# A change to a kernel

A Trainium2 kernel in raw Bass. Each change is traced through the code before it is run; then its result is given, and at the end why.

## The inputs

From the reference program:

~~~python
kernel_name = 'mk_flamingo_gated_d4_seqx_r4_61c94e'
~~~

The reference program's inputs, by name, type and shape:

~~~text
x: float32 [2, 1024, 256]
ctx_1024: float32 [2, 154, 256]
mask_BxS2_bk0: bool [2, 154]
g_xattn: float32 [4]
g_ffn: float32 [4]
L0_xattn_w_q: float32 [256, 256]
L0_xattn_w_k: float32 [256, 256]
L0_xattn_w_v: float32 [256, 256]
L0_ffn_Wr: float32 [256, 8]
L0_ffn_W1: float32 [8, 256, 1024]
L0_ffn_b1: float32 [8, 1024]
L0_ffn_W2: float32 [8, 1024, 256]
L0_ffn_b2: float32 [8, 256]
L1_xattn_ln_x_g: float32 [256]
L1_xattn_ln_x_b: float32 [256]
L1_xattn_ln_l_g: float32 [256]
L1_xattn_ln_l_b: float32 [256]
L1_xattn_q_gamma: float32 [64]
L1_xattn_k_gamma: float32 [64]
L1_xattn_W_q: float32 [256, 256]
L1_xattn_W_kv: float32 [256, 512]
L1_xattn_W_out: float32 [256, 256]
L1_xattn_b_out: float32 [256]
L1_ffn_W1: float32 [8, 256, 512]
L1_ffn_b1: float32 [8, 512]
L1_ffn_W3: float32 [8, 256, 512]
L1_ffn_b3: float32 [8, 512]
L1_ffn_W2: float32 [8, 512, 256]
L1_ffn_b2: float32 [8, 256]
L1_ffn_Wg: float32 [256, 8]
L1_ffn_bg: float32 [8]
L1_ffn_Wf: float32 [256, 256]
L1_ffn_bf: float32 [256]
L2_xattn_w_sim: float32 [768]
L2_xattn_b_sim: float32 [1]
L2_xattn_W_qv: float32 [1024, 256]
L2_xattn_b_qv: float32 [256]
L2_ffn_gate_w: float32 [8, 256]
L2_ffn_gate_b: float32 [8]
L2_ffn_rms_w: float32 [8]
L2_ffn_w1: float32 [8, 256, 512]
L2_ffn_b1: float32 [8, 512]
L2_ffn_w2: float32 [8, 512, 256]
L2_ffn_b2: float32 [8, 256]
L3_xattn_ln_g: float32 [256]
L3_xattn_ln_b: float32 [256]
L3_xattn_Wq: float32 [256, 1024]
L3_xattn_Wkv: float32 [256, 2048]
L3_xattn_Wm: float32 [256, 1024]
L3_xattn_Wo: float32 [1024, 256]
L3_xattn_bo: float32 [256]
L3_ffn_wg: float32 [32, 256]
L3_ffn_w1: float32 [32, 256, 256]
L3_ffn_w2: float32 [32, 256, 256]
L3_ffn_w3: float32 [32, 256, 256]
L3_ffn_sw1: float32 [256, 256]
L3_ffn_sw2: float32 [256, 256]
L3_ffn_sw3: float32 [256, 256]
~~~

## The kernel

This version passes the check below. Parts that the changes do not touch are left out, as marked.

~~~python
from contextlib import ExitStack, contextmanager
import concourse.bass as bass
from concourse import mybir
F32 = mybir.dt.float32
F32R = mybir.dt.float32r
I32 = mybir.dt.int32
U32 = mybir.dt.uint32
ALU = mybir.AluOpType
ACT = mybir.ActivationFunctionType
AX = mybir.AxisListType
P = 128
BATCH, SEQ, D = 2, 1024, 256
TOKENS = BATCH * SEQ
TILES = TOKENS // P
BATCH_TILES = SEQ // P
DC = D // P
CTX = 154
CTX_REST = CTX - P
CHUNKS = ((0, P), (P, CTX_REST))
EPS = 1e-5
SLOTS = 4
TURN_BANKS = 2
class Steps:
    def __init__(self, engine, sem, first=0):
        self.engine, self.sem, self.first, self.n = engine, sem, first, 0
# ... lines 26 to 33 left out
def expert(weights, e):
    return weights[bass.ds(e, 1), :, :].rearrange("a r c -> (a r) c")
def column(tensor, c):
    return tensor[:, bass.ds(c, 1)]
# ... lines 38 to 40 left out
    v, half = scratch
# ... lines 42 to 44 left out
    for _ in range(3):
# ... lines 46 to 94 left out
def turn_act(act, chip, s, psum, scale=None, bias=None):
# ... lines 96 to 109 left out
    def __init__(self, sem, stage, keep=False):
        self.staged, self.turned, self.turned_read = sem(f"{stage}_staged"), sem(f"{stage}_turned"), sem(f"{stage}_turned_read")
        self.copied = sem(f"{stage}_copied") if keep else None
def scope(nc, stack, stage, clear=True):
    def sb(name, shape, dtype=F32):
        return stack.enter_context(nc.sbuf_tensor(f"{stage}_{name}", shape, dtype))
# ... lines 116 to 118 left out
    def sem(name):
        semaphores.append(nc.alloc_semaphore(name=f"{stage}_{name}"))
        return semaphores[-1]
# ... lines 122 to 130 left out
        sb, _, _ = scope(nc, stack, "chip", clear=False)
        self.x = sb("x", [P, TILES, D])
        self.xt = sb("xt", [P, DC, TOKENS])
# ... lines 134 to 140 left out
        self.xn = sb("xn", [P, TILES, D])
        self.before = sb("before", [P, P])
# ... lines 143 to 149 left out
        sb, psum, sem = scope(nc, stack, "setup")
# ... lines 151 to 153 left out
        block = stack.enter_context(nc.Block())
        @block.sync
        def _(sp):
            for b in range(BATCH):
                for c, (row, rows) in enumerate(CHUNKS):
                    sp.dma_start(chip.ctx[0:rows, b, c, :], I["ctx_1024"][b, row:row + rows, :]).then_inc(loaded, 16)
            sp.dma_start(chip.x[:], I["x"].rearrange("b (t p) d -> p (b t) d", p=P)).then_inc(loaded, 16)
            sp.dma_start(chip.gates[:, 0:4], I["g_xattn"].partition_broadcast(P)).then_inc(loaded, 16)
            sp.dma_start(chip.gates[:, 4:8], I["g_ffn"].partition_broadcast(P)).then_inc(loaded, 16)
        @block.gpsimd
        def _(pool):
            pool.memset(chip.ones[:], 1.0).then_inc(made, 1)
            pool.wait_ge(made, 1)
            pool.affine_select(out=chip.ident[:], in_=chip.ones[:], compare_op=ALU.is_equal, fill=0.0,
                               base=0, pattern=[[-1, P]], channel_multiplier=1).then_inc(ident_made, 1)
            pool.affine_select(out=chip.before[:], in_=chip.ones[:], compare_op=ALU.is_gt, fill=0.0,
                               base=0, pattern=[[1, P]], channel_multiplier=-1).then_inc(ident_made, 1)
        @block.tensor
        def _(pe):
            pe.wait_ge(ident_made, 1)
            pe.wait_ge(loaded, 7 * 16)
            for b in range(BATCH):
                for c, (row, rows) in enumerate(CHUNKS):
                    for d in range(DC):
                        ins = pe.transpose(turned[:, b * 2 + c, d * P:d * P + rows],
                                           chip.ctx[0:rows, b, c, d * P:(d + 1) * P], chip.ident[0:rows, 0:rows])
            ins.then_inc(ctx_turned, 1)
        @block.vector
        def _(dve):
            dve.wait_ge(ctx_turned, 1)
            for b in range(BATCH):
                for c, (row, rows) in enumerate(CHUNKS):
                    at = b * CTX + row
                    dve.tensor_copy(chip.ctxt[:, :, at:at + rows],
                                    turned[:, b * 2 + c, 0:D].rearrange("p (d r) -> p d r", d=DC)[:, :, 0:rows]
                                    ).then_inc(ctx_kept, 1)
        @block.scalar
        def _(act):
            act.wait_ge(loaded, 7 * 16)
            act.activation(chip.gates[:], chip.gates[:], ACT.Tanh).then_inc(tanh_done, 1)
def l0_attention(nc, chip, I):
    with ExitStack() as stack:
        sb, psum, sem = scope(nc, stack, "l0a")
# ... lines 197 to 200 left out
        xt = sb("xt", [P, 2, DC, P])
# ... lines 202 to 208 left out
        w_loaded, wv_turned, wv_kept, wqk_done, wqk_kept, keys_done, keys_kept = (sem(n) for n in (
            "w_loaded", "wv_turned", "wv_kept", "wqk_done", "wqk_kept", "keys_done", "keys_kept"))
# ... lines 211 to 214 left out
        block = stack.enter_context(nc.Block())
        @block.sync
        def _(sp):
            for w, name in ((wv, "L0_xattn_w_v"), (wk, "L0_xattn_w_k"), (wq, "L0_xattn_w_q")):
                sp.dma_start(w[:], I[name].rearrange("(c p) d -> p c d", p=P)).then_inc(w_loaded, 16)
# ... lines 220 to 270 left out
        def _(act):
            act.wait_ge(wqk_done, 1)
            act.copy(wqk_t[:], pb[:, :, 0:D]).then_inc(wqk_kept, 1)
            act.wait_ge(keys_done, 1)
            act.mul(keys[:], pc[:, :, 0:BATCH * CTX], D ** -0.5).then_inc(keys_kept, 1)
            with act.Fori(0, BATCH_TILES) as i:
                for u in range(BATCH):
                    act.wait_ge(turned, i * 2 + (u + 1))
                    act.copy(xt[:, u, :, :], pa[:, u, 0:D].rearrange("p (c t) -> p c t", c=DC)).then_inc(xt_kept, 1)
                for u in range(BATCH):
                    act.wait_ge(maxed, i * 2 + (u + 1))
                    act.activation(probs[:, u, :], pb[:, u, 0:CTX], ACT.Exp, bias=neg_max[:, u:u + 1],
                                   accum_out=total[:, u:u + 1]).then_inc(exped, 1)
# ... lines 284 to 359 left out
        yield engine.snap(g, min_val=1, max_val=max_tiles)
# ... lines 361 to 365 left out
def l0_ffn(nc, chip, I):
    E, F = 8, 1024
    FC = F // P
# ... lines 369 to 374 left out
    with ExitStack() as stack:
        sb, psum, sem = scope(nc, stack, "l0f")
        wr = sb("wr", [P, DC, E])
        w1, w2 = sb("w1", [P, 2, DC, F]), sb("w2", [P, 2, FC, D])
# ... lines 379 to 388 left out
        hidden, y_tile = sb("hidden", [P, FC, P]), sb("y_tile", [P, D])
# ... lines 390 to 393 left out
        p_y = psum("p_y", [P, 512])
        turn = TurnSemaphores(sem, "t", keep=True)
# ... lines 396 to 401 left out
        w_loaded = [sem("w_loaded0"), sem("w_loaded1")]
        block = stack.enter_context(nc.Block())
# ... lines 404 to 492 left out
        def _(act):
# ... lines 494 to 500 left out
            def run_expert(e, u, reload):
                with tiles_of_expert(act, tile_counts, e, g, MAX_TILES) as at:
                    act.wait_ge(y_done, at)
                    for f in range(FC):
                        act.wait_ge(h_done, at * FC + (f // CB + 1) * CB)
                        act.activation(hidden[:, f, :], p_hidden[:, f // CB, (f % CB) * P:(f % CB + 1) * P], ACT.Gelu,
                                       bias=column(b1, e * FC + f)).then_inc(h_kept, 1)
# ... lines 508 to 559 left out
def l1_ffn(nc, chip, I):
    E, F, K = 8, 512, 2
    FC = F // P
# ... lines 563 to 566 left out
    with ExitStack() as stack:
        sb, psum, sem = scope(nc, stack, "l1f")
        wg, wf = sb("wg", [P, DC, E]), sb("wf", [P, DC, D])
        w1, w3, w2 = sb("w1", [P, 2, DC, F]), sb("w3", [P, 2, DC, F]), sb("w2", [P, 2, FC, D])
# ... lines 571 to 583 left out
        h3, h13, hidden, y_tile = sb("h3", [P, FC, P]), sb("h13", [P, FC, P]), sb("hidden", [P, FC, P]), sb("y_tile", [P, D])
# ... lines 585 to 588 left out
        p_h = psum("p_h", [P, 4, 512])
        p_y = psum("p_y", [P, 512])
        turn = TurnSemaphores(sem, "t", keep=True)
# ... lines 592 to 598 left out
        w_loaded = [sem("w_loaded0"), sem("w_loaded1")]
        gathered = [sem(f"gathered{q}") for q in range(TILES // 4)]
        block = stack.enter_context(nc.Block())
# ... lines 602 to 659 left out
        def _(pe):
# ... lines 661 to 683 left out
            with pe.Fori(0, E // 2) as i:
                for u in range(2):
                    pe.wait_ge(w_loaded[u], i * 48 + 48)
                    pe.sem_inc(passed, 1)
                    with tiles_of_expert(pe, tile_counts, i * 2 + u, g, MAX_TILES) as at:
# ... lines 689 to 700 left out
                        for f in range(FC):
                            pe.wait_ge(h_kept, at * 2 + (f // 2 + 1))
                            ins = pe.matmul(p_y[:, 0:D], hidden[:, f, :], w2[:, u, f, :], start=f == 0, stop=f == FC - 1)
                        ins.then_inc(y_done, 1)
            pe.wait_ge(b2_loaded, 48)
            for t in range(TILES):
# ... lines 707 to 718 left out
                pe.matmul(p_h[:, 2 + t % 2, 0:D], chip.ones[0:1, :], bf[:], start=False, stop=True).then_inc(out_done, 1)
        @block.scalar
        def _(act):
# ... lines 722 to 727 left out
            act.sem_inc(h_kept, 2)
            g = one_register(act, "l1f_act_g")
            def run_expert(e, u, reload):
                with tiles_of_expert(act, tile_counts, e, g, MAX_TILES) as at:
                    for half in range(2):
                        act.wait_ge(h_done, at * 4 + (2 * half + 1))
                        act.wait_ge(h13_kept, at * 4)
                        for f in (2 * half, 2 * half + 1):
                            act.activation(h3[:, f, :], p_h[:, 2 + half, (f % 2) * P:(f % 2 + 1) * P], ACT.Identity,
                                           bias=column(b13, e * FC + (E * FC + f))).then_inc(h3_kept, 1)
                    act.wait_ge(y_done, at)
                    for half in range(2):
                        act.wait_ge(h13_kept, at * 4 + (2 * half + 2))
                        act.activation(hidden[:, 2 * half:2 * half + 2, :], h13[:, 2 * half:2 * half + 2, :], ACT.Silu).then_inc(h_kept, 1)
                if reload:
                    done = act.snap(g, min_val=1, max_val=MAX_TILES + 1)
                    act.wait_ge(y_done, done)
# ... lines 745 to 750 left out
            for t in range(TILES):
# ... lines 752 to 754 left out
                act.copy(mixed_t[:, t % 4, :], p_h[:, t % 2, 0:D]).then_inc(mixed_kept, 1)
        @block.vector
        def _(dve):
# ... lines 758 to 760 left out
            dve.tensor_copy(b13[:], p_y[:, 0:2 * E * FC]).then_inc(b_kept, 1)
# ... lines 762 to 786 left out
            dve.sem_inc(y_kept, 1)
# ... lines 788 to 793 left out
            with dve.Fori(0, E) as e:
                with tiles_of_expert(dve, tile_counts, e, g, MAX_TILES) as at:
                    dve.wait_ge(h_kept, at * 2)
                    for half in range(2):
                        dve.wait_ge(h_done, at * 4 + (2 * half + 2))
                        for f in (2 * half, 2 * half + 1):
                            dve.wait_ge(h3_kept, at * 4 + (f + 1))
                            dve.scalar_tensor_tensor(h13[:, f, :], p_h[:, half, (f % 2) * P:(f % 2 + 1) * P],
                                                     column(b13, e * FC + f), h3[:, f, :], ALU.add, ALU.mult).then_inc(h13_kept, 1)
                    keep_turned(at + 1)
                    dve.wait_ge(y_done, at + 1)
                    dve.wait_ge(y_free, at)
                    dve.tensor_tensor(y_tile[:], p_y[:, 0:D], tile_of(b2, e), ALU.add).then_inc(y_kept, 1)
# ... lines 807 to 818 left out
def l2_attention(nc, chip, I):
    with ExitStack() as stack:
        sb, psum, sem = scope(nc, stack, "l2a")
# ... lines 822 to 826 left out
        xt, probs, probs_t = sb("xt", [P, 2, DC, P]), sb("probs", [P, 2, CTX]), sb("probs_t", [P, 2, 2, P])
# ... lines 828 to 840 left out
        block = stack.enter_context(nc.Block())
        @block.sync
        def _(sp):
            sp.dma_start(wsim_rows[:], I["L2_xattn_w_sim"].rearrange("(c p) -> c p", p=P)).then_inc(loaded, 16)
            sp.dma_start(b_sim[:], I["L2_xattn_b_sim"].rearrange("(a d) -> a d", a=1)).then_inc(loaded, 16)
            sp.dma_start(w[:], I["L2_xattn_W_qv"].rearrange("(k c p) d -> p k c d", k=4, p=P)).then_inc(w_loaded, 16)
            sp.dma_start(b_qv[:], I["L2_xattn_b_qv"].rearrange("(a d) -> a d", a=1)).then_inc(w_loaded, 16)
        @block.tensor
        def _(pe):
# ... lines 850 to 889 left out
            for b in range(BATCH):
                for c in range(DC):
                    for t in range(BATCH_TILES):
                        at = b * BATCH_TILES + t
                        ins = pe.matmul(pc[:, 1, b * DC + c:b * DC + c + 1], chip.xn[:, at, c * P:(c + 1) * P], attended[:, at:at + 1],
# ... lines 895 to 897 left out
            pe.wait_ge(w_loaded, 32)
            pe.wait_ge(xhq_kept, 2 * TILES + 1)
            for t in range(TILES):
                tokens = slice(t * P, (t + 1) * P)
                if t >= 2:
                    pe.wait_ge(added, t - 1)
                for c in range(DC):
                    pe.matmul(pd[:, t % 2, 0:D], chip.xt[:, c, tokens], w_hc[:, t // BATCH_TILES, c, :], start=c == 0, stop=False)
                    pe.matmul(pd[:, t % 2, 0:D], hq_t[:, c, tokens], w[:, 1, c, :], start=False, stop=False)
                    pe.matmul(pd[:, t % 2, 0:D], xhq_t[:, c, tokens], w[:, 2, c, :], start=False, stop=False)
                pe.matmul(pd[:, t % 2, 0:D], chip.ones[0:1, :], b_qv[:], start=False, stop=True).then_inc(out_done, 1)
        @block.scalar
        def _(act):
            with act.Fori(0, BATCH_TILES) as i:
                for u in range(BATCH):
                    act.wait_ge(turned, i * 2 + (u + 1))
                    act.wait_ge(xhq_kept, i * 4 + 1)
                    act.copy(xt[:, u, :, :], pa[:, u, 0:D].rearrange("p (c t) -> p c t", c=DC)).then_inc(xt_kept, 1)
                for u in range(BATCH):
                    act.wait_ge(maxed, i * 2 + (u + 1))
                    act.activation(probs[:, u, :], pb[:, u, 0:CTX], ACT.Exp, bias=column(neg_max, i + u * BATCH_TILES),
                                   accum_out=total[:, u:u + 1]).then_inc(exped, 1)
                for u in range(BATCH):
                    act.wait_ge(hq_done, i * 2 + (u + 1))
                    act.copy(hq_t[:, :, bass.ds((i + u * BATCH_TILES) * P, P)],
                             pd[:, u, 0:D].rearrange("p (c t) -> p c t", c=DC)).then_inc(hq_kept, 1)
            act.wait_ge(min_steps, 3)
            for b in range(BATCH):
                rows = slice(b * BATCH_TILES, (b + 1) * BATCH_TILES)
                act.activation(attended[:, rows], neg_max[:, rows], ACT.Exp, bias=shift[:, b:b + 1], scale=-1.0,
                               accum_out=sums[:, b:b + 1]).then_inc(exp_done, 1)
        @block.gpsimd
        def _(pool):
            pool.sem_inc(kept, 2)
            pool.sem_inc(xhq_kept, 1)
            with pool.Fori(0, BATCH_TILES) as i:
                for u in range(BATCH):
                    pool.wait_ge(staged, i * 2 + (u + 1))
                    pool.tensor_copy(tile_of(chip.xn, i + u * BATCH_TILES), chip.stage[:, u, :]).then_inc(kept, 1)
                for u in range(BATCH):
                    tokens = bass.ds((i + u * BATCH_TILES) * P, P)
                    pool.wait_ge(xt_kept, i * 2 + (u + 1))
                    pool.tensor_copy(chip.xt[:, :, tokens], xt[:, u, :, :]).then_inc(xhq_kept, 1)
                    pool.wait_ge(hq_kept, i * 2 + (u + 1))
                    pool.tensor_tensor(xhq_t[:, :, tokens], hq_t[:, :, tokens], xt[:, u, :, :], ALU.mult).then_inc(xhq_kept, 1)
        @block.vector
        def _(dve):
# ... lines 945 to 953 left out
            with dve.Fori(0, BATCH_TILES) as i:
                for u in range(BATCH):
                    t = i + u * BATCH_TILES
                    dve.wait_ge(kept, i * 2 + (u + 1))
                    dve.tensor_scalar(chip.stage[:, u, :], tile_of(chip.x, t), column(chip.mean, t),
                                      column(chip.inv_std, t), ALU.subtract, ALU.mult).then_inc(staged, 1)
                for u in range(BATCH):
                    dve.wait_ge(scored, i * 2 + (u + 1))
                    dve.tensor_reduce(column(neg_max, i + u * BATCH_TILES), pb[:, u, 0:CTX], AX.X, ALU.max, negate=True).then_inc(maxed, 1)
# ... lines 963 to 967 left out
                for u in range(BATCH):
                    dve.wait_ge(probs_turned, i * 2 + (u + 1))
                    for c, (row, rows) in enumerate(CHUNKS):
# ... lines 971 to 981 left out
            dve.wait_ge(w_loaded, 32)
# ... lines 983 to 989 left out
def l2_ffn(nc, chip, I):
    E, F = 8, 512
    FC = F // P
    BLOCK = 512
    BLOCKS = TOKENS // BLOCK
    with ExitStack() as stack:
# ... lines 996 to 1018 stand in the diff
            sp.dma_start(b1_rows[:], I["L2_ffn_b1"].rearrange("e (c p) -> (e c) p", p=P)).then_inc(loaded, 16)
            sp.dma_start(b2[:], I["L2_ffn_b2"]).then_inc(loaded, 16)
            sp.dma_start(gate_b[:], I["L2_ffn_gate_b"].partition_broadcast(P)).then_inc(loaded, 16)
            sp.dma_start(rms_w[:], I["L2_ffn_rms_w"].partition_broadcast(P)).then_inc(loaded, 16)
            for u in range(2):
# ... lines 1024 to 1031 stand in the diff
            for c in range(DC):
                pe.transpose(p_s[:, 0, c * E:(c + 1) * E], gate_rows[:, c * P:(c + 1) * P], chip.ident[0:E, 0:E])
            pe.transpose(p_s[:, 0, 32:32 + E * FC], b1_rows[:], chip.ident[0:E * FC, 0:E * FC])
# ... lines 1035 to 1080 stand in the diff
                act.copy(b1_pair[:], b1[:, bass.ds(i * (2 * FC), 2 * FC)]).then_inc(pair_kept, 1)
# ... lines 1082 to 1102 stand in the diff
                                   gate_b[:].unsqueeze(1).to_broadcast([P, TILES, E]), ALU.add))
            step(dve.tensor_tensor(squares[:], logits[:], logits[:], ALU.mult))
            step(dve.tensor_reduce(best[:], squares[:], AX.X, ALU.add))
            inverse_root(dve, step, root[:], best[:], 1.0 / E, 1.1920929e-07, (weight[:], other[:]))
            step(dve.tensor_tensor(logits[:], logits[:], spread(root[:], E), ALU.mult))
            step(dve.tensor_tensor(logits[:], logits[:], rms_w[:].unsqueeze(1).to_broadcast([P, TILES, E]), ALU.mult))
            step(dve.tensor_reduce(best[:], logits[:], AX.X, ALU.max))
# ... lines 1110 to 1122 stand in the diff
            step(dve.reciprocal(weight[:], weight[:]))
            step(dve.tensor_scalar(other[:], weight[:], 1e-6, None, ALU.add))
            step(dve.reciprocal(other[:], other[:]))
            step(dve.tensor_tensor(weight[:], weight[:], other[:], ALU.mult))
            step(dve.tensor_scalar(weight[:], weight[:], chip.gates[:, 6:7], None, ALU.mult))
            with dve.Fori(0, TILES // 4) as i:
                for u in range(4):
                    t = i * 4 + u
                    dve.scalar_tensor_tensor(tile_of(chip.x, t), tile_of(y, t), column(weight, t), tile_of(chip.x, t),
                                             ALU.mult, ALU.add).then_inc(added, 1)
HEAD = 64
KEYS = SEQ + CTX
KEY_CHUNKS = 10
BLOCK = 512
BLOCKS_PER_BATCH = SEQ // BLOCK
# ... lines 1138 to 1146 left out
def part_columns(part):
    if part == "kc":
        return slice(SEQ, KEYS)
    return slice(int(part[1]) * BLOCK, (int(part[1]) + 1) * BLOCK)
def head_rows(h):
    return (slice(0, HEAD), slice(HEAD, P)) if h == 0 else (slice(HEAD, P), slice(0, HEAD))
def extra_rows(h):
    return slice(HEAD, HEAD + 8) if h == 0 else slice(0, 8)
def second_rows(h):
    return slice(0, HEAD + 8) if h == 0 else slice(0, P)
# ... lines 1157 to 1167 left out
class Attention:
    def __init__(self, sb, psum, sem, projected, gate, out_t=None):
# ... lines 1170 to 1175 left out
        self.pt = sb("pt", [P, PT_SLOTS, BLOCK])
        self.maxima = sb("maxima", [P, 16])
        self.minus = sb("minus", [8, 8])
        self.out = sb("out", [P, 2, BLOCK])
        self.totals = sb("totals", [P, BLOCK // P])
        self.inverse = sb("inverse", [1, BLOCK])
        self.shared = sb("shared", [P, BLOCK])
# ... lines 1183 to 1190 left out
        self.spread_done, self.ot_done, self.passed = sem("spread_done"), sem("ot_done"), sem("passed")
# ... lines 1192 to 1198 left out
    def uses_before(self, unit):
        first, each = len(self.first_order), len(self.order)
        return unit * each + first, unit * (each // 2) + first // 2
# ... lines 1202 to 1213 left out
class Mask:
    def __init__(self, row, ones, columns):
        self.row, self.ones, self.columns = row, ones, columns
# ... lines 1217 to 1230 left out
def side_pe(pe, chip, a, uses, name, unit, u, project, group=None):
    bank = a.side[:, uses.bank(name), :]
# ... lines 1233 to 1237 left out
        ins = pe.transpose(bank[0:8, 0:P], a.maxima[:, h * 8:h * 8 + 8], chip.ident[:])
# ... lines 1239 to 1245 left out
        ins = pe.matmul(bank[:, 0:D], a.out_t[:, u, t * P:(t + 1) * P], project.w_out(unit, u, t), start=True, stop=True)
    else:
        ins = project.pe(pe, bank, name, unit, u)
# ... lines 1249 to 1251 left out
    hi, _ = head_rows(h)
# ... lines 1253 to 1258 left out
        at, end = c * BLOCK, min((c + 1) * BLOCK, KEYS)
        masked = mask is not None and c == 2
        ins = pe.matmul(a.s_bank[:, c, 0:end - at], lhs, a.k1[hi, u, h, at:end], start=True, stop=not masked)
# ... lines 1262 to 1267 left out
    at = {}
# ... lines 1269 to 1280 left out
        at[name] = 32 + j
    return at
def attention_pe(pe, chip, a, unit, u, uses, project, mask=None, following=True):
    slots = side_slots(bool(a.parts))
    pe.wait_ge(a.dup_kept, unit * 10 + 10)
    before = uses.read
    for bank in range(2):
# ... lines 1288 to 1296 left out
        ins = pe.matmul(a.o_bank[0:HEAD + 1, :], a.v[0:rows, u, c, h, :], a.pt[0:rows, n % PT_SLOTS, :],
                        start=c == 0, stop=c == KEY_CHUNKS - 1)
# ... lines 1299 to 1319 left out
def attention_act(act, a, unit, u, uses, scale, project, mask=None, following=True):
    slots = side_slots(bool(a.parts))
    for n in range(SLOTS_OF_UNIT):
# ... lines 1323 to 1328 left out
        bias = mask.columns[0:rows, u * 2 + c - 8:u * 2 + c - 7] if mask is not None and c >= 8 else 0.0
        act.activation(a.pt[0:rows, n % PT_SLOTS, :], a.st_bank[0:rows, n % 2, :], ACT.Exp, bias=bias, scale=scale).then_inc(a.exped, 1)
# ... lines 1331 to 1337 left out
def keep_group(act, a, unit, g):
    act.wait_ge(a.pv_done, unit * SLOTS_OF_UNIT + (10 * (g + 1) + PT_SLOTS))
    act.wait_ge(a.ot_done, number(unit, g))
    act.copy(a.out[0:HEAD + 1, g % 2, :], a.o_bank[0:HEAD + 1, :]).then_inc(a.o_kept, 1)
def keep_part_act(act, a, uses, name, unit, u):
    if name[0] in "no":
        return
    bank = a.side[:, uses.bank(name), :]
# ... lines 1346 to 1354 left out
    to, columns = (a.q1 if name[0] == "q" else a.k1), part_columns(name)
    for h in range(2):
        hi, _ = head_rows(h)
        act.copy(to[hi, u, h, columns], bank[hi, 0:columns.stop - columns.start]).then_inc(a.hi_kept, 1)
def keep_part_dve(dve, a, uses, name, unit, u):
    bank = a.side[:, uses.bank(name), :]
# ... lines 1361 to 1369 left out
    columns = part_columns(name)
# ... lines 1371 to 1375 left out
        ins = dve.tensor_tensor(out, bank[hi, 0:columns.stop - columns.start], source[hi, u, h, columns].bitcast(F32), ALU.subtract)
# ... lines 1377 to 1385 left out
def attention_dve(dve, chip, a, unit, u, uses, project, following=True):
# ... lines 1387 to 1427 left out
    b, (hi, _) = g // 2, head_rows(g % 2)
# ... lines 1429 to 1439 left out
def attention_sync(sp, a, unit, u, extra=None):
# ... lines 1441 to 1453 left out
        ins = act.copy(a.out[HEAD:HEAD + 1, 1, n * P:(n + 1) * P], chip.ones[HEAD:HEAD + 1, :])
# ... lines 1455 to 1465 left out
def double_parts(pool, a, unit, u):
    for j, name in enumerate(Q_PARTS):
        pool.wait_ge(a.hi_kept, unit * 10 + 2 * (j + 1))
        pool.sem_inc(a.passed, 1)
        columns = part_columns(name)
# ... lines 1471 to 1477 left out
def first_maxima_pe(pe, chip, a, project, mask=None):
# ... lines 1479 to 1510 left out
def l1_attention(nc, chip, I):
    PAIRS = 2
    INNER = 2 * HEAD * PAIRS
    HEADS = 2 * PAIRS
    CT = 2 * BATCH
    SCALE = HEAD ** -0.5
    OFF = 1e30
    with ExitStack() as kept_stack:
        sb, _, sem = scope(nc, kept_stack, "l1a")
# ... lines 1520 to 1527 left out
        with ExitStack() as stack:
            sb, psum, sem = scope(nc, stack, "l1p")
            w = sb("w", [P, DC, 3 * INNER])
            rows_in, columns = sb("rows_in", [10, P]), sb("columns", [P, 10])
# ... lines 1532 to 1536 left out
            sums, inv, half, value = (sb(n, [P, TILES + CT, 2 * HEADS]) for n in ("sums", "inv", "half", "value"))
            pq, pv, pt, pc = psum("pq", [P, 2, 512]), psum("pv", [P, 2, 512]), psum("pt", [P, 2, 512]), psum("pc", [P, 2, 512])
            turn = TurnSemaphores(sem, "t")
# ... lines 1540 to 1549 left out
            def _(sp):
                for k, name in enumerate(("ln_x_g", "ln_x_b", "ln_l_g", "ln_l_b")):
                    sp.dma_start(rows_in[2 * k:2 * k + 2, :], I["L1_xattn_" + name].rearrange("(c p) -> c p", p=P)).then_inc(loaded, 16)
                for k, name in enumerate(("q_gamma", "k_gamma")):
                    for h in range(2):
                        sp.dma_start(rows_in[8 + k:9 + k, h * HEAD:(h + 1) * HEAD],
                                     I["L1_xattn_" + name].rearrange("(a d) -> a d", a=1)).then_inc(loaded, 16)
                sp.dma_start(mask_bytes[:], I["mask_BxS2_bk0"].rearrange("b c -> (b c)").rearrange("(a d) -> a d", a=1)).then_inc(loaded, 16)
                sp.dma_start(gb[:], I["L1_xattn_b_out"].partition_broadcast(P)).then_inc(loaded, 16)
                sp.dma_start(w[:, :, 0:INNER], I["L1_xattn_W_q"].rearrange("(c p) n -> p c n", p=P)).then_inc(w_loaded, 16)
                sp.dma_start(w[:, :, INNER:3 * INNER], I["L1_xattn_W_kv"].rearrange("(c p) n -> p c n", p=P)).then_inc(w_loaded, 16)
                sp.dma_start(wo[:], I["L1_xattn_W_out"].rearrange("(c p) n -> p c n", p=P)).then_inc(wo_loaded, 16)
            LOADED = 10 * 16
            @block.gpsimd
            def _(pool):
                pool.memset(c_stats[:], 0.0).then_inc(made, 1)
                pool.memset(sums[:], 1.0).then_inc(made, 1)
                pool.memset(mask_ones[:].bitcast(F32), 1.0).then_inc(made, 1)
            @block.tensor
            def _(pe):
# ... lines 1570 to 1592 left out
                for t in range(TILES + CT):
# ... lines 1594 to 1597 left out
                    if t < TILES:
                        source, at, first = chip.xt, t * P, 0
                    else:
                        source, at, first = ctxn_t, (t - TILES) // 2 * CTX + CHUNKS[t % 2][0], INNER
# ... lines 1602 to 1617 left out
            def _(act):
# ... lines 1619 to 1626 left out
                for k in range(CT):
# ... lines 1628 to 1630 left out
                    for c in range(DC):
                        ins = act.activation(ctxn_t[:, c, at:at + rows], pt[:, k % 2, c * P:c * P + rows], ACT.Identity,
                                             bias=columns[:, 2 + c:3 + c], scale=columns[:, c:c + 1])
                    ins.then_inc(c_kept, 1)
                for t in range(TILES + CT):
                    rows, bank, first = tile_rows(t), t % 2, 0 if t < TILES else INNER
# ... lines 1637 to 1655 left out
            def _(dve):
# ... lines 1657 to 1674 left out
                for t in range(TILES + CT):
                    rows, first = tile_rows(t), 0 if t < TILES else INNER
# ... lines 1677 to 1686 left out
                for t in range(TILES + CT):
                    rows, first = tile_rows(t), 0 if t < TILES else INNER
                    part = qk[0:rows, t, first:2 * INNER].rearrange("p (h d) -> p h d", d=HEAD)
                    dve.tensor_tensor(part, part, spread(inv[0:rows, t, first // HEAD:2 * HEADS], HEAD), ALU.mult).then_inc(scaled, 1)
        with ExitStack() as stack:
# ... lines 1692 to 1697 left out
            def source_of(name, pair, b):
                columns = part_columns(name)
# ... lines 1700 to 1734 left out
            def _(pe):
                pe.sem_inc(a.pv_done, PT_SLOTS)
                pe.wait_ge(wo_loaded, 16)
                first_maxima_pe(pe, chip, a, project, mask)
                attention_units(pe, PAIRS, lambda unit, u, following: attention_pe(
                    pe, chip, a, unit, u, uses_of(unit, following), project, mask, following))
                last = BATCH * PAIRS - 1
                for name in LAST_OUT:
                    side_pe(pe, chip, a, a.epilogue(last), name, last, 1, project, number(last, 3))
            @block.scalar
            def _(act):
                attention_start_act(act, chip, a)
                for n in range(8):
                    keep_hi_act(act, 0, 0, n)
                attention_units(act, PAIRS, lambda unit, u, following: attention_act(
                    act, a, unit, u, uses_of(unit, following), SCALE, project, mask, following))
            @block.vector
            def _(dve):
                dve.wait_ge(a.prepared, PREPARED)
                for n in range(8):
                    keep_lo_dve(dve, 0, 0, n)
                dve.sem_inc(a.ot_done, 1)
                first_maxima_dve(dve, a)
                attention_units(dve, PAIRS, lambda unit, u, following: attention_dve(
                    dve, chip, a, unit, u, uses_of(unit, following), project, following))
                attention_end(None, dve, None, a, BATCH * PAIRS - 1)
                for name in LAST_OUT:
                    add_output(dve, chip, a, a.epilogue(BATCH * PAIRS - 1), name, 1)
            @block.gpsimd
            def _(pool):
                attention_prepare(pool, chip, a)
                pool.wait_ge(a.prepared, PREPARED)
                pool.sem_inc(a.spread_done, 1)
                double_parts(pool, a, 0, 0)
                attention_units(pool, PAIRS, lambda unit, u, following: attention_pool(pool, a, unit, u, following))
                attention_end(None, None, pool, a, BATCH * PAIRS - 1)
            @block.sync
            def _(sp):
                attention_units(sp, PAIRS, lambda unit, u, following: attention_sync(sp, a, unit, u))
                attention_end(sp, None, None, a, BATCH * PAIRS - 1)
def l3_attention(nc, chip, I):
    PAIRS = 8
    INNER = 2 * HEAD * PAIRS
    SCALE = HEAD ** -0.5
    with ExitStack() as stack:
        sb, psum, sem = scope(nc, stack, "l3a")
# ... lines 1781 to 1785 left out
        turn = TurnSemaphores(sem, "t")
        loaded, norm_steps, x_biased, gb_made, ln_turned, ln_kept, w_loaded, wo_loaded = (sem(n) for n in (
            "loaded", "norm_steps", "x_biased", "gb_made", "ln_turned", "ln_kept", "w_loaded", "wo_loaded"))
        block = stack.enter_context(nc.Block())
# ... lines 1790 to 1846 left out
        def _(pe):
            pe.sem_inc(a.pv_done, PT_SLOTS)
            pe.wait_ge(loaded, 48)
            pe.transpose(a.side[:, 0, 0:2 * DC], ln_rows[:], chip.ident[0:2 * DC, 0:2 * DC]).then_inc(ln_turned, 1)
            turn_pe(pe, chip, turn, a.st_bank)
            pe.wait_ge(turn.turned_read, TURN_BANKS + TILES)
            pe.wait_ge(wo_loaded, 16)
            first_maxima_pe(pe, chip, a, project)
            attention_units(pe, PAIRS, lambda unit, u, following: attention_pe(
                pe, chip, a, unit, u, (a.cycle if following else a.last)(unit), project, following=following))
            last = BATCH * PAIRS - 1
            for name in LAST_OUT:
                side_pe(pe, chip, a, a.epilogue(last), name, last, 1, project, number(last, 3))
        @block.scalar
        def _(act):
            attention_start_act(act, chip, a)
            act.wait_ge(ln_turned, 1)
            act.copy(ln[:], a.side[:, 0, 0:2 * DC]).then_inc(ln_kept, 1)
            act.wait_ge(ln_kept, 1)
            turn_act(act, chip, turn, a.st_bank, scale=ln[:, 0:DC], bias=ln[:, DC:2 * DC])
            for name in a.parts:
                keep_part_act(act, a, a.prologue, name, 0, 0)
            attention_units(act, PAIRS, lambda unit, u, following: attention_act(
                act, a, unit, u, (a.cycle if following else a.last)(unit), SCALE, project, following=following))
# ... lines 1871 to 1888 left out
        def _(pool):
            attention_prepare(pool, chip, a)
            pool.wait_ge(a.prepared, PREPARED)
            pool.sem_inc(a.spread_done, 1)
            double_parts(pool, a, 0, 0)
            attention_units(pool, PAIRS, lambda unit, u, following: attention_pool(pool, a, unit, u, following=following))
            attention_end(None, None, pool, a, BATCH * PAIRS - 1)
def l3_ffn(nc, chip, I):
    E, F, K = 32, 256, 4
    G, KEPT_GROUPS = 8, 4
    FC = F // P
    CAP = TOKENS * K * 5 // (E * 4)
# ... lines 1901 to 1908 left out
        sb, psum, sem = scope(nc, stack, "l3f")
        wg_rows, wg = sb("wg_rows", [E, D]), sb("wg", [P, DC, E])
        sw1, sw3, sw2 = sb("sw1", [P, DC, F]), sb("sw3", [P, DC, F]), sb("sw2", [P, FC, D])
        w1, w3, w2 = sb("w1", [P, 2, DC, F]), sb("w3", [P, 2, DC, F]), sb("w2", [P, 2, FC, D])
# ... lines 1913 to 1922 left out
        x_rows, xt = sb("x_rows", [P, 2, 3, D]), sb("xt", [P, 2, DC, CAP])
        silu, hidden, y_rows = sb("silu", [P, FC, CAP]), sb("hidden", [P, FC, CAP]), sb("y_rows", [P, 2, 3, D])
        fetched = [chip.xt[:].rearrange("p c (t d) -> p (c t) d", d=D)] + [sb(f"fetched{k}", [P, TILES, D]) for k in range(1, K)]
        p_xt, p_h, p_y = psum("p_xt", [P, DC, 512]), psum("p_h", [P, 4, 512]), psum("p_y", [P, 2, 512])
        turn = TurnSemaphores(sem, "t", keep=True)
# ... lines 1928 to 1933 left out
        w_loaded = [sem("w_loaded0"), sem("w_loaded1")]
# ... lines 1935 to 1937 left out
        block = stack.enter_context(nc.Block())
# ... lines 1939 to 1969 left out
            def run(e, u, i, more):
                if more:
                    sp.wait_ge(x_turned, e + 1)
                    load_rows(sp, e + 2, u)
                    sp.wait_ge(y_done, e * 3 + 4)
                    load_expert(sp, e + 2, u)
# ... lines 1976 to 1993 left out
            def run(e, u, i, more):
                pool.wait_ge(y_kept, e * 3 + 4)
                for dram, rows in slot_rows(slots_y, y_rows, e, u):
                    pool.dma_start(dram, rows).then_inc(y_stored[u], 16)
                pool.wait_ge(y_stored[u], i * 32 + 32)
                pool.sem_inc(y_free, 1)
# ... lines 2000 to 2083 left out
            def run(e, u, i, more):
                for f in range(FC):
                    act.wait_ge(h_done, e * FC + (f + 1))
                    act.wait_ge(h_kept, e * FC + 1)
                    act.activation(silu[:, f, :], p_h[:, f, 0:CAP], ACT.Silu).then_inc(silu_kept, 1)
# ... lines 2089 to 2181 left out
        _, _, sem = scope(nc, stack, "store")
        stored = sem("stored")
        block = stack.enter_context(nc.Block())
        @block.sync
        def _(sp):
            sp.dma_start(out.rearrange("b (t p) d -> p (b t) d", p=P), chip.x[:]).then_inc(stored, 16)
            sp.wait_ge(stored, 16)
def build(nc, I, out):
    with ExitStack() as stack:
        chip = Chip(nc, stack)
# ... lines 2192 to 2206 left out
    arrays, I = {}, {}
# ... lines 2208 to 2210 left out
        I[name] = nc.dram_tensor(f"in_{name}", a.shape, mybir.dt.from_np(a.dtype), kind="ExternalInput").ap()
# ... lines 2212 to 2215 left out
~~~

## The check

Each version is built for the chip and then run in the instruction-level simulator with its race detector on. The run must end, and the outputs must be finite and agree with the reference within bounds. A version can fail by a data race, a semaphore race, a deadlock, NaN or inf, wrong values, a read of memory that it has not written, or a refusal by the build. The simulator fills memory that was never written with NaN and refuses most reads of bytes that still belong to an earlier tile.

## Change 1, to the kernel above

~~~diff
--- before.py
+++ after.py
@@ -996,23 +996,31 @@
         sb, psum, sem = scope(nc, stack, "l2f")
         gate_rows, gate_w = sb("gate_rows", [E, D]), sb("gate_w", [P, DC, E])
         gate_b, rms_w = sb("gate_b", [P, E]), sb("rms_w", [P, E])
-        w1, w2 = sb("w1", [P, 2, DC, F]), sb("w2", [P, 2, FC, D])
+        w, w_hi, w_lo = sb("w", [P, 2, 2, DC * F]), sb("w_hi", [P, 2, 2, DC * F], F32R), sb("w_lo", [P, 2, 2, DC * F], F32R)
+        x_hi, x_lo = sb("x_hi", [P, DC, TOKENS], F32R), sb("x_lo", [P, DC, TOKENS], F32R)
         b1_rows, b1, b2 = sb("b1_rows", [E * FC, P]), sb("b1", [P, E * FC]), sb("b2", [E, D])
         b1_pair = sb("b1_pair", [P, 2 * FC])
         logits, squares = sb("logits", [P, TILES, E]), sb("squares", [P, TILES, E])
         best, root, weight, other = (sb(n, [P, TILES]) for n in ("best", "root", "weight", "other"))
-        hidden = sb("hidden", [P, 2, FC, BLOCK])
-        y = sb("y", [P, TILES, D])
+        hidden = sb("hidden", [P, FC, BLOCK])
+        hidden_hi, hidden_lo = sb("hidden_hi", [P, 2, FC, BLOCK], F32R), sb("hidden_lo", [P, 2, FC, BLOCK], F32R)
+        y = chip.xn
         p_h, p_y, p_s = psum("p_h", [P, FC, 512]), psum("p_y", [P, 2, 512]), psum("p_s", [P, 2, 512])
         turn = TurnSemaphores(sem, "t")
         (loaded, gate_turned, gate_kept, norm_steps, routed, squared, exped, route_steps, h_done, h_kept, pair_kept, y_done, y_kept, added) = (
             sem(n) for n in ("loaded", "gate_turned", "gate_kept", "norm_steps", "routed", "squared", "exped", "route_steps",
                              "h_done", "h_kept", "pair_kept", "y_done", "y_kept", "added"))
+        w_hi_made, w_lo_made, x_hi_made, x_lo_made, lo_made = (sem(n) for n in ("w_hi_made", "w_lo_made", "x_hi_made", "x_lo_made", "lo_made"))
         w_loaded = [sem("w_loaded0"), sem("w_loaded1")]
         block = stack.enter_context(nc.Block())
         def load_expert(engine, e, u):
-            engine.dma_start(w1[:, u, :, :], expert(I["L2_ffn_w1"], e).rearrange("(c p) f -> p c f", p=P)).then_inc(w_loaded[u], 16)
-            engine.dma_start(w2[:, u, :, :], expert(I["L2_ffn_w2"], e).rearrange("(c p) d -> p c d", p=P)).then_inc(w_loaded[u], 16)
+            for k, (name, width) in enumerate((("L2_ffn_w1", F), ("L2_ffn_w2", D))):
+                engine.dma_start(w[:, u, k, :].rearrange("p (c n) -> p c n", n=width),
+                                 expert(I[name], e).rearrange("(c p) n -> p c n", p=P)).then_inc(w_loaded[u], 16)
+        def pairs(engine, run):
+            with engine.Fori(0, E // 2 - 1) as i:
+                run(i, True)
+            run(E // 2 - 1, False)
         @block.sync
         def _(sp):
             sp.dma_start(gate_rows[:], I["L2_ffn_gate_w"]).then_inc(loaded, 16)
@@ -1024,8 +1032,16 @@
                 load_expert(sp, u, u)
             with sp.Fori(1, E // 2) as i:
                 for u in range(2):
-                    sp.wait_ge(y_done, i * (4 * BLOCKS) + (u + 1 - 2) * 2 * BLOCKS + 1)
+                    sp.wait_ge(w_lo_made, i * 2 + (u - 1))
                     load_expert(sp, i * 2 + u, u)
+        @block.gpsimd
+        def _(pool):
+            with pool.Fori(0, E // 2) as i:
+                for u in range(2):
+                    pool.wait_ge(w_loaded[u], i * 32 + 32)
+                    pool.wait_ge(y_done, i * (4 * BLOCKS) + (2 * u * BLOCKS + 1))
+                    pool.sem_inc(w_hi_made, 1)
+                    pool.tensor_copy(w_hi[:, u, :, :], w[:, u, :, :]).then_inc(w_hi_made, 1)
         @block.tensor
         def _(pe):
             pe.wait_ge(loaded, 80)
@@ -1035,46 +1051,59 @@
             pe.matmul(p_s[:, 0, 128:128 + D], chip.ones[0:E, :], b2[:], start=True, stop=True).then_inc(gate_turned, 1)
             turn_pe(pe, chip, turn, p_h)
             pe.wait_ge(gate_kept, 3)
-            pe.sem_inc(y_done, 1)
+            pe.sem_inc(y_done, 1 + 4 * BLOCKS)
             for t in range(TILES):
                 pe.wait_ge(turn.turned_read, TURN_BANKS + t + 1)
                 for c in range(DC):
                     ins = pe.matmul(p_s[:, 1, t * E:(t + 1) * E], chip.xt[:, c, t * P:(t + 1) * P], gate_w[:, c, :],
                                     start=c == 0, stop=c == DC - 1)
             ins.then_inc(routed, 1)
-            with pe.Fori(0, E // 2) as i:
+            def run(i, more):
+                first = more
                 def make_hidden(n):
                     u, b = n // BLOCKS, n % BLOCKS
                     at = i * (2 * BLOCKS) + n
                     if b == 0:
-                        pe.wait_ge(w_loaded[u], i * 32 + 32)
+                        pe.wait_ge(w_lo_made, i * 2 + (u + 1))
+                    if first:
+                        pe.wait_ge(x_lo_made, b + 1)
+                    tokens = slice(b * BLOCK, (b + 1) * BLOCK)
                     for f in range(FC):
                         pe.wait_ge(h_kept, at * FC + (f + 1))
                         for c in range(DC):
-                            ins = pe.matmul(p_h[:, f, :], w1[:, u, c, f * P:(f + 1) * P], chip.xt[:, c, b * BLOCK:(b + 1) * BLOCK],
-                                            start=c == 0, stop=c == DC - 1)
+                            columns = slice(c * F + f * P, c * F + (f + 1) * P)
+                            for part, (a, x) in enumerate(((w_hi, x_hi), (w_hi, x_lo), (w_lo, x_hi))):
+                                ins = pe.matmul(p_h[:, f, :], a[:, u, 0, columns], x[:, c, tokens],
+                                                start=c == 0 and part == 0, stop=c == DC - 1 and part == 2)
                         ins.then_inc(h_done, 1)
                 def multiply_out(n):
                     u, b = n // BLOCKS, n % BLOCKS
                     at = i * (2 * BLOCKS) + n
-                    pe.wait_ge(h_kept, at * FC + 2 * FC)
+                    pe.wait_ge(lo_made, at * FC + FC + FC)
                     for bank in range(2):
                         pe.wait_ge(y_kept, at * 2 + (bank + 1))
                         for half in range(2):
                             j = 2 * bank + half
                             for f in range(FC):
-                                ins = pe.matmul(p_y[:, bank, half * D:(half + 1) * D], hidden[:, n % 2, f, j * P:(j + 1) * P],
-                                                w2[:, u, f, :], start=f == 0, stop=f == FC - 1)
+                                for part, (h, a) in enumerate(((hidden_hi, w_hi), (hidden_hi, w_lo), (hidden_lo, w_hi))):
+                                    ins = pe.matmul(p_y[:, bank, half * D:(half + 1) * D], h[:, n % 2, f, j * P:(j + 1) * P],
+                                                    a[:, u, 1, f * D:(f + 1) * D], start=f == 0 and part == 0,
+                                                    stop=f == FC - 1 and part == 2)
                         ins.then_inc(y_done, 1)
                 make_hidden(0)
                 for n in range(2 * BLOCKS):
                     if n + 1 < 2 * BLOCKS:
                         make_hidden(n + 1)
                     multiply_out(n)
+            pairs(pe, run)
         @block.scalar
         def _(act):
             turn_act(act, chip, turn, p_h)
             act.wait_ge(gate_kept, 3)
+            for b in range(BLOCKS):
+                tokens = slice(b * BLOCK, (b + 1) * BLOCK)
+                act.wait_ge(turn.turned_read, TURN_BANKS + 4 * (b + 1))
+                act.copy(x_hi[:, :, tokens], chip.xt[:, :, tokens]).then_inc(x_hi_made, 1)
             act.sem_inc(h_kept, FC)
             with act.Fori(0, E // 2) as i:
                 act.wait_ge(h_kept, i * (2 * BLOCKS * FC) + FC)
@@ -1082,21 +1111,32 @@
                 act.wait_ge(pair_kept, i + 1)
                 for n in range(2 * BLOCKS):
                     at = i * (2 * BLOCKS) + n
-                    act.wait_ge(y_done, i * (4 * BLOCKS) + max(2 * (n - 1), 0) + 1)
+                    act.wait_ge(y_done, i * (4 * BLOCKS) + max(2 * (n - 1), 0) + (1 + 4 * BLOCKS))
                     for f in range(FC):
+                        bias = column(b1_pair, (n // BLOCKS) * FC + f)
+                        act.wait_ge(lo_made, at * FC + (f + 1))
                         act.wait_ge(h_done, at * FC + (f + 1))
-                        act.activation(hidden[:, n % 2, f, :], p_h[:, f, :], ACT.Gelu,
-                                       bias=column(b1_pair, (n // BLOCKS) * FC + f)).then_inc(h_kept, 1)
+                        act.activation(hidden_hi[:, n % 2, f, :], p_h[:, f, :], ACT.Gelu, bias=bias)
+                        act.activation(hidden[:, f, :], p_h[:, f, :], ACT.Gelu, bias=bias).then_inc(h_kept, 1)
             act.wait_ge(route_steps, 20)
             act.activation(logits[:], logits[:], ACT.Exp, scale=2.0).then_inc(exped, 1)
         @block.vector
         def _(dve):
+            def split_weights(e, u):
+                dve.wait_ge(w_hi_made, e * 2 + 2)
+                dve.tensor_tensor(w_lo[:, u, :, :], w[:, u, :, :], w_hi[:, u, :, :].bitcast(F32), ALU.subtract).then_inc(w_lo_made, 1)
             row_statistics(dve, chip, norm_steps, 0, chip.x)
             dve.wait_ge(gate_turned, 1)
             dve.tensor_copy(gate_w[:], p_s[:, 0, 0:DC * E].rearrange("p (c e) -> p c e", c=DC)).then_inc(gate_kept, 1)
             dve.tensor_copy(b1[:], p_s[:, 0, 32:32 + E * FC]).then_inc(gate_kept, 1)
             dve.tensor_copy(y[:], p_s[:, 0, 128:128 + D].unsqueeze(1).to_broadcast([P, TILES, D])).then_inc(gate_kept, 1)
             normalize_dve(dve, chip, turn, chip.x)
+            split_weights(0, 0)
+            for b in range(BLOCKS):
+                tokens = slice(b * BLOCK, (b + 1) * BLOCK)
+                dve.wait_ge(x_hi_made, b + 1)
+                dve.tensor_tensor(x_lo[:, :, tokens], chip.xt[:, :, tokens], x_hi[:, :, tokens].bitcast(F32), ALU.subtract
+                                  ).then_inc(x_lo_made, 1)
             dve.wait_ge(routed, 1)
             step = Steps(dve, route_steps)
             step(dve.tensor_tensor(logits[:], p_s[:, 1, 0:TILES * E].rearrange("p (t e) -> p t e", e=E),
@@ -1110,13 +1150,28 @@
             step(dve.tensor_tensor(logits[:], logits[:], spread(best[:], E), ALU.subtract))
             dve.sem_inc(route_steps, 1)
             dve.sem_inc(y_kept, 2)
-            with dve.Fori(0, E // 2) as i:
+            dve.sem_inc(lo_made, FC)
+            def add_up(i, n):
+                b = n % BLOCKS
+                for bank in range(2):
+                    dve.wait_ge(y_done, i * (4 * BLOCKS) + (2 * n + bank + 2 + 4 * BLOCKS))
+                    part = y[:, b * 4 + 2 * bank:b * 4 + 2 * bank + 2, :].rearrange("p t d -> p (t d)")
+                    dve.tensor_tensor(part, p_y[:, bank, :], part, ALU.add).then_inc(y_kept, 1)
+            def run(i, more):
                 for n in range(2 * BLOCKS):
-                    b = n % BLOCKS
-                    for bank in range(2):
-                        dve.wait_ge(y_done, i * (4 * BLOCKS) + (2 * n + bank + 2))
-                        part = y[:, b * 4 + 2 * bank:b * 4 + 2 * bank + 2, :].rearrange("p t d -> p (t d)")
-                        dve.tensor_tensor(part, p_y[:, bank, :], part, ALU.add).then_inc(y_kept, 1)
+                    at = i * (2 * BLOCKS) + n
+                    for f in range(FC):
+                        dve.wait_ge(h_kept, at * FC + (f + 1 + FC))
+                        dve.tensor_tensor(hidden_lo[:, n % 2, f, :], hidden[:, f, :], hidden_hi[:, n % 2, f, :].bitcast(F32),
+                                          ALU.subtract).then_inc(lo_made, 1)
+                    if n >= 1:
+                        add_up(i, n - 1)
+                    if n == 1:
+                        split_weights(i * 2 + 1, 1)
+                    if n == BLOCKS + 1 and more:
+                        split_weights(i * 2 + 2, 0)
+                add_up(i, 2 * BLOCKS - 1)
+            pairs(dve, run)
             dve.wait_ge(exped, 1)
             step = Steps(dve, route_steps, 20)
             step(dve.tensor_reduce(weight[:], logits[:], AX.X, ALU.add))
~~~

### Trace

1. Inventory, in diff order.
   - Allocations: `w1`/`w2` become `w`, `w_hi`, `w_lo`, each `[P, 2, 2, 1024]`. `x_hi`, `x_lo`, `hidden_hi`, `hidden_lo` are new, `hidden` loses its pair axis, `y` becomes `chip.xn`, and five semaphores are added.
   - `load_expert` fills `w[:, u, k, :]`; `pairs` peels the last pair.
   - SP: reload gate moves from `y_done` to `w_lo_made`.
   - Pool: new block that copies `w` into `w_hi`.
   - PE: `y_done` seed goes from 1 to `1 + 4 * BLOCKS`; three products per matmul; new waits on `w_lo_made`, `x_lo_made`, `lo_made`.
   - ACT: makes `x_hi`; writes `hidden_hi` and `hidden`; shifted `y_done` wait.
   - DVE: `split_weights`, `x_lo`, `hidden_lo`, `add_up`.

2. Constants: E=8, FC=4, BLOCKS=4, DC=2. One expert has 4 blocks, and `multiply_out` increments `y_done` by 2 per block, so 8 per expert and 16 per pair. The seed is 17. After expert e is finished, `y_done` is 17 + 8(e+1): 25 after expert 0, 33 after expert 1, 41 after expert 2, 81 after expert 7.

3. Operands. Each weight copy takes 2·2·1024·4 = 16 KiB per partition. The stage grows by about 72 KiB and its full total cannot be formed from the printed lines. w1 seen as (c n) is 2·512 = 1024 and w2 is 4·256 = 1024, so both fill slot k exactly. Pool touches only SBUF. `add_up` has one PSUM input, `p_y`. Each F32R operand is written under an F32R name before PE reads it, and the subtractions read the bitcast. No illegal operand appears.

4. `hidden` in one slot: does ACT overwrite block at−1 before DVE has read it? ACT waits `lo_made, at * FC + (f + 1)`. With the seed of 4, DVE's increment for (at−1, f) brings it to 4 + 4(at−1) + f + 1 = 4at + f + 1. Equal, so that closes. First trip: at=0, f=3 needs 4, which the seed gives.

5. `hidden_hi[:, n % 2]`: is PE finished with block n−2? ACT waits 16i + max(2(n−1), 0) + 17. Block n−2 of pair i ends at 17 + 16i + 2(n−1), equal for n ≥ 2. For n=0 the wait is 16i + 17, the end of the previous pair, which covers block 6 and block 7. The `hidden_hi` activation has no increment, but the next activation on the same FIFO engine has one; DVE and PE wait for that later completion. `hidden_lo[n % 2]` follows `add_up(i, n - 2)` on DVE, or the previous pair's end. Closed.

6. Could the loop lock? PE's `make_hidden(4)` needs `w_lo_made` = 2i + 2. DVE issues `split_weights(2i+1, 1)` at n=1, after `add_up(i, 0)`, and PE runs `make_hidden(1)` and `multiply_out(0)` before that, so progress exists. `make_hidden(0)` of the next pair needs 2i + 3, made by DVE at n=5. The final pair skips it by `more`. The last `add_up` needs 16i + 2·7 + 1 + 2 + 16 = 16i + 33, the pair's end. No cycle there.

7. `w_lo` overwrites. At n=5, `add_up(i, 4)` has waited for 17 + 16i + 10, so expert 2i, blocks 0 to 3, is finished before slot 0 is rewritten. At n=1, `add_up(i, 0)` shows the previous pair finished, so slot 1 is free. That half of the weights is ordered.

8. `w` overwrites. SP for expert 2i+u waits `w_lo_made, i * 2 + (u - 1)`: expert 2 waits 1, expert 3 waits 2, expert 6 waits 5. That is the split of expert e−2, whose own wait on `w_hi_made` follows Pool's copy. Both readers of `w` are therefore past. This load no longer waits for `y_done` itself.

9. `w_hi` overwrites. Pool waits `w_loaded[u], i * 32 + 32` and `y_done, i * (4 * BLOCKS) + (2 * u * BLOCKS + 1)`, which gives 16i + 8u + 1. For expert 2i+u to reuse slot u, expert 2(i−1)+u must be finished: 17 + 8(2i + u − 1) = 16i + 8u + 9. Does the printed wait reach it?
   - i=0: waits are 1 and 9, both met by the seed; nothing earlier occupies the slots.
   - i=1, u=0: wait 17; expert 0 ends at 25. The seed alone is 17.
   - i=1, u=1: wait 25; expert 1 ends at 33.
   - i=2, u=0: wait 33; expert 2 ends at 41.
   - i=3, u=1: wait 57; expert 5 ends at 65.
   Each is 8 short, one whole expert.

10. Can another chain supply the missing order for expert 2? `w_loaded[0]` at 64 follows SP's load, which follows `w_lo_made` ≥ 1, which is `split_weights(0, 0)`. DVE issues that right after `normalize_dve`, before `x_lo` and before the routing steps. Pool's earlier copy, expert 1, waits only for its load and a `y_done` of 9. Nothing in this chain includes a PE read of `w_hi[:, 0]` for expert 0. PE itself waits `w_lo_made` ≥ 1 for the same event and then reads `w_hi[:, 0, 0, ...]` and `w_hi[:, 0, 1, ...]` through four blocks.
    Pool's `tensor_copy(w_hi[:, 0, :, :], ...)` for expert 2 is thus unordered against all of expert 0's matmuls. The overview in the Trainium skill says engines run in parallel and synchronize only through semaphores, and no semaphore connects these two.

11. Pool's neighbour `sem_inc(w_hi_made, 1)`: two increments per expert against a wait of 2e + 2. Could the sem_inc for expert 1 supply the second count while copy 0 is still in flight? The PSUM page of the Trainium skill warns that a sequencer increment is no completion signal. How this builder attaches `sem_inc` is not printed, so this stays a possible second fault in the early phase.

12. Remaining places. `x_lo_made` waits b+1 run to 4, in DVE order. Only `x_hi` and `x_lo` feed the experts, while `chip.xt` remains for routing. `y` in `chip.xn` is filled before `normalize_dve`; `turn` has no `keep`, and no printed line here writes `xn` besides through `y`. Nothing new fails there.

13. Weighing: the `w_hi` overwrite is unordered on every schedule and recurs at every later reuse of a slot. Wrong expert weights would follow from it, but the detector should meet the Pool write against the PE reads before outputs are compared. The `w_hi_made` count is less certain. The forecast is a data race on `w_hi`.

Verdict before the run: it fails with a data race (chance of passing: 4 in 100).

### Result

The version failed with a semaphore race.

~~~text
SemaphoreRace: DVE (I-9808) waits for semaphore $117 l2f_w_hi_made >= 2, which can be met by Pool (I-7740) (incremented it to 1), Pool (I-7741) (incremented it to 2) and also by Pool (I-7740) (incremented it to 1), Pool (I-7746) (incremented it to 3): on hardware the wait may pass after either.
~~~

## Trying a fix

Step 11: DVE's wait for 2 can count expert 1's `sem_inc` (I-7746) instead of copy I-7741, beside I-7740. Counting copies alone cures it. Step 9's `w_hi` overwrite also stands; its `y_done` wait needs 8 more.

~~~diff
--- before.py
+++ after.py
@@ -1040,6 +1040,5 @@
                 for u in range(2):
                     pool.wait_ge(w_loaded[u], i * 32 + 32)
-                    pool.wait_ge(y_done, i * (4 * BLOCKS) + (2 * u * BLOCKS + 1))
-                    pool.sem_inc(w_hi_made, 1)
+                    pool.wait_ge(y_done, i * (4 * BLOCKS) + (2 * u * BLOCKS + 1 + 2 * BLOCKS))
                     pool.tensor_copy(w_hi[:, u, :, :], w[:, u, :, :]).then_inc(w_hi_made, 1)
         @block.tensor
@@ -1124,5 +1123,5 @@
         def _(dve):
             def split_weights(e, u):
-                dve.wait_ge(w_hi_made, e * 2 + 2)
+                dve.wait_ge(w_hi_made, e + 1)
                 dve.tensor_tensor(w_lo[:, u, :, :], w[:, u, :, :], w_hi[:, u, :, :].bitcast(F32), ALU.subtract).then_inc(w_lo_made, 1)
             row_statistics(dve, chip, norm_steps, 0, chip.x)
~~~

Copy e alone now brings `w_hi_made` to e + 1. Pool waits for 16i + 8u + 9: the seed of 17 meets 9 and 17, and expert 2 waits for 25, the end of expert 0. The split at n = 5 follows blocks 0 to 4, so no cycle forms. The patch takes no space. The main risk is a hidden fault, such as the `hidden_hi` activation without its own increment. Chance of passing: 88 in 100.

The patched version passed the check.

The run passed, which confirms that the two hunks suffice together. It does not prove the changed `y_done` line of the first hunk, which no run tested alone, and the patched version was not run on a chip. The patch cures the reported fault: nothing is lost but the standalone increment and an overlap that was itself the second fault. In place of the changed `y_done` line, PE could add a seed of `1 + 2 * BLOCKS`, with the waits of ACT and DVE lowered to match.

## Why change 1 failed

A wait for at least a count tolerates an increment that it did not count, and that could stand in for a counted one, only if that increment is ordered after the wait, or after the increments counted. Expert 1's `sem_inc` is behind `w_loaded[1]` >= 32 and `y_done` >= 9, which the seed of 17 meets; neither follows expert 0's copy.

Before the change no split existed: PE waited for the loads themselves, and SP reloaded a slot only after PE's `y_done` for it.

A chip could be harmed: the Trainium skill's PSUM page says semaphore ops are sequencer instructions, whose increment may fire while an earlier engine instruction is in flight. `split_weights` could then subtract unfinished `w_hi` (not run).

The second fault, found by recount and reported by no run, has its own rule: a slot may be rewritten only by an instruction that is ordered, directly or through other waits, after the completion of the slot's last reader.

The trace in hindsight. Step 11 asked the right question and cited the right warning, then stopped at "possible second fault". It left open how `sem_inc` is attached, but the printed code sufficed: the copy carries its own `.then_inc(w_hi_made, 1)`, and expert 1's waits name nothing that follows expert 0's copy.

Step 8 is false where it says the split's wait "follows Pool's copy"; it assumed that a count of 2 proves that copy finished.

Step 13 ranked by certainty and expected the detector to meet `w_hi` first. `split_weights(0, 0)` precedes even expert 0's matmuls, since PE waits on `w_lo_made`, whereas the overwrite needs expert 2.

The overwrite of steps 9 and 10 recounts correctly, though no run reported it. The patched version waits for 16i + 8u + 9, so it does not have that fault.

To carry over. Where a standalone `sem_inc` and an instruction's completion increment feed one semaphore, check each increment that a wait does not count and that could stand in for one that it counts, using the waits' actual values and seeds: it must be ordered after the wait or after the increments that the wait counts. A later `sem_inc` that is ordered after neither can stand in for the completion.
